# A change to a kernel

A Trainium2 kernel in Tile for eight cores. Each change is traced through the code before it is run; then its result is given, and at the end why.

## The inputs

From the reference program:

~~~python
kernel_name = 'mk_seq_postln_d1_jaxref_r4_702da6'
_drawn_inputs = setup_float32
def setup_float32(seed: int=0):
    np.random.seed(seed)
    _w = jnp.asarray
    def _L0_attn_setup():
        import jax, jax.numpy as jnp
        import numpy as np
        B, T, D = (4, 512, 256)
        def ste_sign(x):
            return jax.lax.stop_gradient(jnp.sign(x) - x) + x
        key = jax.random.key(0)
        kx, kq, kk, kv = jax.random.split(key, 4)
        return {'x': jax.random.normal(kx, (B, T, D), dtype=jnp.float32), 'bv_q': jax.random.normal(kq, (D,), dtype=jnp.float32) * 0.02, 'bv_k': jax.random.normal(kk, (D,), dtype=jnp.float32) * 0.02, 'bv_v': jax.random.normal(kv, (D,), dtype=jnp.float32) * 0.02}
    _L0_attn_in = _L0_attn_setup()
    def _L0_ffn_setup():
        import math
        import jax, jax.numpy as jnp
        import numpy as np
        CAPACITY_FACTOR = 1.25
        key = jax.random.key(0)
        ks = jax.random.split(key, 5)
        B, S, H, F, E = (4, 1024, 256, 256, 32)
        scale_in = 1.0 / math.sqrt(H)
        scale_mid = 1.0 / math.sqrt(F)
        return {'x': jax.random.normal(ks[0], (B, S, H), dtype=jnp.float32), 'w_router': jax.random.normal(ks[1], (H, E), dtype=jnp.float32) * scale_in, 'w_gate': jax.random.normal(ks[2], (E, H, F), dtype=jnp.float32) * scale_in, 'w_up': jax.random.normal(ks[3], (E, H, F), dtype=jnp.float32) * scale_in, 'w_down': jax.random.normal(ks[4], (E, F, H), dtype=jnp.float32) * scale_mid}
    _L0_ffn_in = _L0_ffn_setup()
    _d = {'L0_attn_x': _L0_attn_in['x'], 'L0_attn_bv_q': _L0_attn_in['bv_q'], 'L0_attn_bv_k': _L0_attn_in['bv_k'], 'L0_attn_bv_v': _L0_attn_in['bv_v'], 'L0_ffn_w_router': _L0_ffn_in['w_router'], 'L0_ffn_w_gate': _L0_ffn_in['w_gate'], 'L0_ffn_w_up': _L0_ffn_in['w_up'], 'L0_ffn_w_down': _L0_ffn_in['w_down']}
    _x0 = _d['L0_attn_x']
    _d['L0_attn_x'] = jax.random.normal(jax.random.fold_in(jax.random.key(0), 1), (4, 2048, 256), dtype=_x0.dtype)
    del _x0
    return _d
def setup_float32(seed=0):
    import zlib
    import numpy as np
    out = dict(_drawn_inputs(seed))
    spreads = {}
    factors = {}
    for name, (base, spread) in spreads.items():
        noise = np.random.default_rng([zlib.crc32(name.encode()), seed]).standard_normal(out[name].shape)
        drawn = base * np.exp(spread * noise) if base else spread * noise
        out[name] = jnp.asarray(drawn.astype(out[name].dtype))
    for name, factor in factors.items():
        out[name] = (out[name] * factor).astype(out[name].dtype)
    return out
def setup_inputs():
    return {k: jnp.asarray(v).astype(jnp.bfloat16) for k, v in setup_float32(0).items()}
~~~

## The kernel

This version passes the check below.

~~~python
from concourse import mybir
from concourse.libnrt import PhysicalAddress, get_dma_mask_from_physical, logical_to_physical_core_id
import concourse.bass as bass
G = [list(range(8))]
BF = mybir.dt.bfloat16
F16 = mybir.dt.float16
F32 = mybir.dt.float32
I32 = mybir.dt.int32
U32 = mybir.dt.uint32
ALU = mybir.AluOpType
AF = mybir.ActivationFunctionType
ET = mybir.EngineType
AX = mybir.AxisListType
EPS = 1e-5
MAGIC = 1.5 * 2.0**23
TINY = 2.0**-126
W = 52
NX = 9
NS = 512
NG = 2
ARMS = 512
CAP = 320.0
def input_shard_spec():
    return {"L0_attn_x": (("core_a", "core_b"), None, None)}
def kernel(tc, ins, outs):
    nc = tc.nc
    out = outs[0]
    x = ins["L0_attn_x"]
    bvq, bvk, bvv = ins["L0_attn_bv_q"], ins["L0_attn_bv_k"], ins["L0_attn_bv_v"]
    wr_d = ins["L0_ffn_w_router"]
    with (
        tc.sbuf_pool(name="keep", bufs=1) as keep,
        tc.psum_pool(name="ps", bufs=1) as ps,
    ):
        def bank_y(shape, dt, name):
            return ps.tile(shape, dt, name=name, tag="y", bufs=4)
        def bank_s(shape, dt, name):
            return ps.tile(shape, dt, name=name, tag="s", bufs=3)
        def bank_m(shape, dt, name):
            return ps.tile(shape, dt, name=name, tag="m", bufs=1)
        def kt(shape, dt, name):
            return keep.tile(shape, dt, name=name)
        wts = kt([128, 3, 32, 2, 256], BF, "wts")
        hb = kt([128, 8, 256], BF, "hb")
        logit = kt([128, 8, 32], F32, "logit")
        og = kt([128, 8, 2, 32], BF, "og")
        mx = kt([128, 8, 8], F32, "mx")
        mi = kt([128, 8, 8], U32, "mi")
        pk = kt([128, 40], F32, "pk")
        gpk = kt([128, 8, 40], F32, "gpk")
        slot = kt([128, 8], F32, "slot")
        ident = kt([128, 128], BF, "ident")
        identf = kt([16, 16], F32, "identf")
        ones = kt([128, 128], BF, "ones")
        ustr = kt([128, 128], BF, "ustr")
        usib = kt([128, 128], BF, "usib")
        dif = kt([128, 128], F32, "dif")
        maskb = kt([128, 192], BF, "maskb")
        iot8 = kt([128, 8], F32, "iot8")
        iotp = kt([128, 8], F32, "iotp")
        iot8h = kt([128, 8], F32, "iot8h")
        iote = kt([128, 32], F32, "iote")
        ioteu = kt([128, 32], U32, "ioteu")
        pidc = kt([128, 1], F32, "pidc")
        pc = kt([128, 1], F32, "pc")
        bc = kt([128, 1], F32, "bc")
        wcol = kt([128, 1], F32, "wcol")
        wc2 = kt([128, 1], F32, "wc2")
        sp = kt([128, 4], F32, "sp")
        io16 = kt([128, NS], F16, "io16")
        bef = kt([128, 8], F32, "bef")
        same = kt([128, 8], F32, "same")
        odd = kt([128, 8], F32, "odd")
        rsa = kt([128, 8], F32, "rsa")
        nba = kt([128, 8], F32, "nba")
        zero32 = kt([128, 32], F32, "zero32")
        wr = kt([128, 2, 32], BF, "wr")
        cq = kt([128, 2], F32, "cq")
        bvec = kt([128, 2, 2], BF, "bvec")
        early_cm = tc.sbuf_pool(name="early", bufs=1)
        early = early_cm.__enter__()
        xs = early.tile([128, 16, 256], BF, name="xs")
        vv = early.tile([128, 16, 256], BF, name="vv")
        st = early.tile([128, 2, 2048], BF, name="st")
        qt = early.tile([128, 2, 1024], BF, name="qt")
        mval = early.tile([128, 192], F32, name="mval")
        bvb = early.tile([128, 256], BF, name="bvb")
        xq = early.tile([128, 8, 256], BF, name="xq")
        man = tc.manual_schedule(engines={ET.PE, ET.Activation, ET.DVE, ET.Pool})
        man.__enter__()
        nc.scalar.dma_start(out=bvec[:, 0], in_=bvq[:].rearrange("(h p) -> p h", p=128))
        nc.scalar.dma_start(out=bvec[:, 1], in_=bvk[:].rearrange("(h p) -> p h", p=128))
        nc.gpsimd.dma_start(out=bvb[:], in_=bvv[:].rearrange("(o d) -> o d", o=1).to_broadcast([128, 256]))
        nc.vector.memset(ones[:], 1.0)
        warm = kt([128, 1], F32, "warm")
        nc.vector.memset(warm[:], 0.0)
        epsc = kt([128, 1], F32, "epsc")
        nc.vector.memset(epsc[:], EPS / 4)
        nc.sync.dma_start(out=wr[:], in_=wr_d[:].rearrange("(h p) e -> p h e", p=128))
        nc.scalar.activation(warm[:], warm[:], AF.Sigmoid)
        nc.gpsimd.iota(dif[:], pattern=[[1, 128]], base=0, channel_multiplier=-1, allow_small_or_imprecise_dtypes=True)
        nc.vector.tensor_scalar(ident[:], dif[:], 0.0, None, op0=ALU.is_equal)
        def load_x(c):
            nc.sync.dma_start(
                out=xs[:, 4 * c : 4 * c + 4],
                in_=x[0, 512 * c : 512 * c + 512].rearrange("(k p) d -> p k d", p=128),
            )
        for c in range(4):
            load_x(c)
        apar = nc.scalar.partition_id() & 1
        for c in range(2):
            nc.scalar.dma_start(
                out=xq[:, 4 * c : 4 * c + 4],
                in_=x[0].rearrange("(j a two) d -> two a j d", two=2, a=128)[bass.ds(apar, 1)].rearrange("o a j d -> (o a) j d")[:, 4 * c : 4 * c + 4],
            )
        for e4 in range(8):
            for m, nm in enumerate(("L0_ffn_w_gate", "L0_ffn_w_up", "L0_ffn_w_down")):
                nc.sync.dma_start(
                    out=wts[:, m, 4 * e4 : 4 * e4 + 4],
                    in_=ins[nm][4 * e4 : 4 * e4 + 4].rearrange("e (c p) f -> p e c f", p=128),
                )
        wu = bank_m([128, 128], F32, "wu")
        for _ in range(36):
            nc.tensor.matmul(wu[:], ones[:], ones[:], start=True, stop=True)
        ppid = nc.gpsimd.partition_id()
        vpar = nc.vector.partition_id() & 1
        def iota(t, pattern, mult, base=0):
            nc.gpsimd.iota(t, pattern=pattern, base=base, channel_multiplier=mult, allow_small_or_imprecise_dtypes=True)
        def sign_inplace(o, i, eng=nc.vector):
            eng.tensor_scalar(o, i, -TINY, TINY, op0=ALU.max, op1=ALU.min)
            eng.tensor_scalar(o, o, 1.0 / TINY, None, op0=ALU.mult)
        sgs, tps = {}, {}
        def prep_sign(c):
            sgs[c] = early.tile([128, 4, 256], BF, name="sg", bufs=2)
            sign_inplace(sgs[c][:], xs[:, 4 * c : 4 * c + 4])
        def prep_tr(c):
            tps[c] = [bank_s([128, 4, 128], BF, "tp") for _ in range(2)]
            for h in range(2):
                for k in range(4):
                    nc.tensor.transpose(tps[c][h][:, k], sgs[c][:, k, 128 * h : 128 * h + 128], ident[:])
                o = st[:, h, 512 * c : 512 * c + 512]
                i = tps[c][h][:].rearrange("p k t -> p (k t)")
                if h == 0:
                    nc.scalar.copy(o, i)
                else:
                    nc.vector.tensor_copy(o, i)
        def prep_q(c, h):
            o = qt[:, h, 256 * c : 256 * c + 256]
            par = apar if h == 0 and c < 2 else vpar
            i = st[:, h, 512 * c : 512 * c + 512].rearrange("p (i two) -> p two i", two=2)[:, bass.ds(par, 1)].rearrange("p o i -> p (o i)")
            if h == 0 and c < 2:
                nc.scalar.activation(o, i, AF.Copy, scale=cq[:, h : h + 1])
            else:
                nc.vector.tensor_scalar(o, i, cq[:, h : h + 1], None, op0=ALU.mult)
        def prep_v(c):
            for k in range(4):
                nc.gpsimd.tensor_tensor(vv[:, 4 * c + k], xs[:, 4 * c + k], bvb[:], op=ALU.mult)
        iota(iot8[:], [[1, 8]], 0)
        iota(iotp[:], [[0, 4], [1, 2]], 0)
        iota(mval[:], [[2, 192]], -1, base=-128)
        nc.gpsimd.tensor_copy(pidc[:], iot8[:, bass.ds(ppid, 1)])
        nc.gpsimd.tensor_copy(pc[:], iotp[:, bass.ds(ppid, 1)])
        nc.gpsimd.tensor_scalar(mval[:], mval[:], pc[:], 0.0, op0=ALU.add, op1=ALU.is_lt)
        nc.gpsimd.tensor_scalar(maskb[:], mval[:], -30000.0, None, op0=ALU.mult)
        sign_inplace(bvb[:], bvb[:], nc.gpsimd)
        nc.vector.memset(zero32[:], 0.0)
        nc.vector.tensor_scalar(ustr[:], dif[:], 0.0, None, op0=ALU.is_gt)
        nc.vector.tensor_scalar(identf[:], dif[0:16, 0:16], 0.0, None, op0=ALU.is_equal)
        prep_sign(0)
        prep_sign(1)
        sign_inplace(bvec[:], bvec[:])
        nc.vector.tensor_tensor(cq[:], bvec[:, 0], bvec[:, 1], op=ALU.mult)
        prep_tr(0)
        prep_q(0, 1)
        prep_tr(1)
        prep_q(0, 0)
        prep_q(1, 0)
        prep_q(1, 1)
        prep_v(0)
        prep_v(1)
        def consts():
            iota(iote[:], [[1, 32]], 0)
            iota(ioteu[:], [[1, 32]], 0)
            iota(wcol[:], [[1, 1]], 1)
            iota(sp[:], [[128, 4]], 1)
            iota(iot8h[:], [[1, 4], [0, 2]], 0)
            iota(io16[:], [[1, NS]], 0)
            yield
            yield
            yield
            nc.vector.tensor_scalar(wc2[:], wcol[:], -float(W), -float(W + NS), op0=ALU.mult, op1=ALU.add)
            nc.vector.tensor_scalar(bc[:], pidc[:], pc[:], 0.5, op0=ALU.subtract, op1=ALU.mult)
            nc.vector.tensor_scalar(usib[:], dif[:], pc[:], 0.0, op0=ALU.add, op1=ALU.is_gt)
            nc.vector.tensor_scalar(bef[:], iot8h[:], bc[:], None, op0=ALU.is_lt)
            nc.vector.tensor_scalar(same[:], iot8h[:], bc[:], None, op0=ALU.is_equal)
            nc.vector.tensor_scalar(odd[:], iot8[:], pidc[:], None, op0=ALU.not_equal)
            nc.vector.tensor_tensor(same[:], same[:], odd[:], op=ALU.mult)
        def rstd(mv, n, eps, y, nb):
            eng = nc.gpsimd
            v = keep.tile([128, n], F32, name=f"rv{n}", bufs=2)
            t = keep.tile([128, n], F32, name=f"rt{n}", bufs=2)
            nm = keep.tile([128, n], F32, name=f"rm{n}", bufs=2)
            eng.tensor_scalar(v[:], mv[:, :, 1], eps, None, op0=ALU.add)
            eng.tensor_scalar(nm[:], mv[:, :, 0], -1.0, None, op0=ALU.mult)
            eng.tensor_scalar(y.bitcast(I32), v[:].bitcast(I32), -0.5, 1597463007.0, op0=ALU.mult, op1=ALU.add)
            eng.tensor_scalar(v[:], v[:], -0.5, None, op0=ALU.mult)
            for _ in range(2):
                eng.tensor_tensor(t[:], y, y, op=ALU.mult)
                eng.tensor_tensor(t[:], t[:], v[:], op=ALU.mult)
                eng.tensor_scalar(t[:], t[:], 1.5, None, op0=ALU.add)
                eng.tensor_tensor(y, t[:], y, op=ALU.mult)
            eng.tensor_tensor(nb, nm[:], y, op=ALU.mult)
        def stats(src, mv):
            stt = keep.tile([128, 6], F32, name="bst", bufs=4)
            nc.vector.bn_stats(stt[:], src)
            nc.vector.bn_aggr(mv, stt[:])
        yts = {}
        mvs = {}
        ats = {}
        def qk(g, kb):
            base = 4 * g
            j0 = max(kb // 2, base)
            diag = kb // 2 >= base
            at = early.tile([128, 512], BF, name="at", bufs=4)
            n = 128 * (base + 4 - j0)
            q0 = 128 * j0
            sc = bank_s([128, 512], F32, "sc")
            for h in range(2):
                nc.tensor.matmul(
                    sc[:, 0:n], st[:, h, 128 * kb : 128 * kb + 128], qt[:, h, q0 : q0 + n],
                    start=h == 0, stop=(h == 1 and not diag),
                )
            if diag:
                m0 = 64 if kb % 2 == 0 else 0
                nc.tensor.matmul(sc[:, 0:128], ident[:], maskb[:, m0 : m0 + 128], start=False, stop=True)
            nc.scalar.activation(at[:, 0:n], sc[:, 0:n], AF.Sigmoid, scale=0.25)
            ats[g, kb] = at
        def av(g, kb):
            base = 4 * g
            j0 = max(kb // 2, base)
            if kb == 0:
                yts[g] = [bank_y([128, 2, 256], F32, "yacc") for _ in range(2)]
                mvs[g] = keep.tile([128, 4, 2], F32, name="mv1", bufs=2)
            yt, at = yts[g], ats[g, kb]
            for j in range(j0, base + 4):
                y = yt[(j - base) // 2]
                nc.tensor.matmul(
                    y[:, j % 2], at[:, 128 * (j - j0) : 128 * (j - j0) + 128], vv[:, kb],
                    start=kb == 0 and j % 2 == 0, stop=False, skip_group_check=True,
                )
                if kb == 2 * j + 1:
                    nc.tensor.matmul(y[:, j % 2], ident[:], xq[:, j], start=False, stop=True, skip_group_check=True)
            if kb % 4 == 3 and kb // 2 > base:
                stt = [keep.tile([128, 6], F32, name="bst", bufs=4) for _ in range(2)]
                for jj in range(2):
                    nc.vector.bn_stats(stt[jj][:], yt[(kb // 2 - base) // 2][:, jj])
                for jj in range(2):
                    nc.vector.bn_aggr(mvs[g][:, kb // 2 - base - 1 + jj], stt[jj][:])
        ga = kt([128, 8], F32, "ga")
        gate_ = [None]
        pjl = {}
        dl_ = []
        nos, ois, exs, xts, pts, yTs = {}, {}, {}, {}, {}, {}
        hts = {}
        def normal(g, pr):
            yt, mv = yts[g], mvs[g]
            c = slice(4 * g + 2 * pr, 4 * g + 2 * pr + 2)
            rstd(mv[:, 2 * pr : 2 * pr + 2], 2, EPS, rsa[:, c], nba[:, c])
            for _ in range({(0, 0): 14, (0, 1): 10, (1, 0): 8, (1, 1): 6}[g, pr]):
                yield
            for jj in range(2):
                j = 4 * g + 2 * pr + jj
                if g:
                    if jj:
                        yield
                        yield
                    nc.scalar.activation(hb[:, j], yt[pr][:, jj], AF.Identity, scale=rsa[:, j : j + 1], bias=nba[:, j : j + 1])
                else:
                    nc.vector.tensor_scalar(hb[:, j], yt[pr][:, jj], rsa[:, j : j + 1], nba[:, j : j + 1], op0=ALU.mult, op1=ALU.add)
            yield
        def center(g, pr):
            yt, mv = yts[g], mvs[g]
            if pr == 0:
                hts[g] = keep.tile([128, 4, 2, 128], BF, name="ht", bufs=1)
            ht = hts[g]
            ce = keep.tile([128, 2, 256], BF, name="ce", bufs=2)
            if g and pr:
                yield
            for jj in range(2):
                nc.vector.tensor_scalar(ce[:, jj], yt[pr][:, jj], mv[:, 2 * pr + jj, 0:1], None, op0=ALU.subtract)
                if g and pr and jj == 0:
                    yield
            for _ in range(3 if g and pr else 4):
                yield
            tpb = bank_m([128, 2, 2, 128], BF, "tpb")
            for jj in range(2):
                for h in range(2):
                    nc.tensor.transpose(tpb[:, jj, h], ce[:, jj, 128 * h : 128 * h + 128], ident[:])
            nc.vector.tensor_copy(ht[:, 2 * pr : 2 * pr + 2], tpb[:])
            yield
        def route(g):
            base = 4 * g
            js = slice(base, base + 4)
            ht = hts[g]
            for _ in range(1 + g):
                yield
            lg = bank_m([128, 4, 32], F32, "lg")
            for jj in range(4):
                for h in range(2):
                    nc.tensor.matmul(lg[:, jj], ht[:, jj, h], wr[:, h], start=h == 0, stop=h == 1)
            nc.vector.tensor_copy(logit[:, js], lg[:])
            yield
            for j in range(base, base + 4):
                nc.vector.max(mx[:, j], logit[:, j])
            if g:
                yield
            for j in range(base, base + 4):
                nc.vector.max_index(mi[:, j], mx[:, j], logit[:, j])
            if g:
                yield
            ib = ioteu[:].rearrange("p (o e) -> p o e", o=1).to_broadcast([128, 4, 32])
            mb = mi[:, js, 0:1].to_broadcast([128, 4, 32])
            nc.vector.tensor_tensor(og[:, js, 0], ib, mb, op=ALU.is_equal)
            nc.vector.tensor_tensor(og[:, js, 1], ib, mb, op=ALU.is_gt)
            yield
            yield
            rk = bank_m([128, 5, 2, 32], F32, "rk")
            for jj in range(4):
                j = base + jj
                nc.tensor.matmul(rk[:, 4], ones[:], og[:, j], start=jj == 0, stop=jj == 3, skip_group_check=True)
                nc.tensor.matmul(
                    rk[:, 0:4, 0], ones[:], og[:, j : j + 1, 1].to_broadcast([128, 4, 32]), start=False, stop=False, skip_group_check=True
                )
                if jj < 3:
                    nc.tensor.matmul(
                        rk[:, jj + 1 : 4, 0], ones[:], og[:, j : j + 1, 0].to_broadcast([128, 3 - jj, 32]), start=False, stop=False,
                        skip_group_check=True,
                    )
            nc.tensor.matmul(rk[:, 0:4, 0], ustr[:], og[:, js, 0], start=False, stop=True, skip_group_check=True)
            prod = keep.tile([128, 4, 32], F32, name="prod", bufs=2)
            nc.vector.tensor_tensor(prod[:], rk[:, 0:4, 0], og[:, js, 0], op=ALU.mult)
            nos[g] = no = keep.tile([128, 2, 32], F32, name=f"no{g}")
            nc.vector.tensor_copy(no[:], rk[:, 4])
            nc.vector.tensor_reduce(slot[:, js], prod[:], axis=AX.X, op=ALU.add)
            ois[g] = oi = keep.tile([1, 32], I32, name=f"oi{g}")
            nc.vector.tensor_copy(oi[:], no[0:1, 1])
            yield
        def dispatch(g):
            base = 4 * g
            xt = keep.tile([128, 2, NS + W], BF, name=f"xt{g}", tag="xy", bufs=3)
            nc.gpsimd.memset(xt[:, :, NS:], 0.0)
            pjs = []
            for jj in range(4):
                pj = keep.tile([128, NS], BF, name="pj", bufs=8)
                nc.vector.tensor_scalar(pj[:], io16[:], slot[:, base + jj : base + jj + 1], None, op0=ALU.is_equal)
                pjs.append(pj)
                if jj % 2:
                    yield
            if g:
                dl_.append(1)
                yield
                yield
            pjl[g] = pjs
            xp = [bank_y([128, 512], F32, "xp") for _ in range(2)]
            for jj in range(4):
                for h in range(2):
                    nc.tensor.matmul(xp[h][:], hb[:, base + jj, 128 * h : 128 * h + 128], pjs[jj][:], start=jj == 0, stop=jj == 3)
            nc.vector.tensor_copy(xt[:, 0, 0:NS], xp[0][:])
            if g:
                yield
            nc.scalar.copy(xt[:, 1, 0:NS], xp[1][:])
            xts[g] = xt
            yield
        def extras(g):
            no = nos[g]
            def col(name):
                return keep.tile([128, 32], F32, name=name, bufs=2)
            cnt, off = no[:, 0], no[:, 1]
            t0, nx, ei, ee, s0, s1, vvv = (col(n) for n in ("t0", "nx", "ei", "ee", "s0", "s1", "vvv"))
            es = keep.tile([128, 2], F32, name="es", bufs=2)
            nc.vector.tensor_scalar(t0[:], cnt, 1.0 / W, -(W + 1.0) / (2.0 * W), op0=ALU.mult, op1=ALU.add)
            nc.vector.tensor_scalar(t0[:], t0[:], MAGIC, None, op0=ALU.add)
            yield
            nc.vector.tensor_scalar(nx[:], t0[:], MAGIC, 0.0, op0=ALU.subtract, op1=ALU.max)
            nc.vector.tensor_tensor_scan(ei[:], nx[:], zero32[:], 0.0, op0=ALU.add, op1=ALU.add)
            yield
            nc.vector.tensor_tensor(ee[:], ei[:], nx[:], op=ALU.subtract)
            nc.vector.tensor_scalar(s0[:], ee[:], wcol[:], None, op0=ALU.is_le)
            yield
            nc.vector.scalar_tensor_tensor(s1[:], ei[:], wcol[:], s0[:], op0=ALU.is_gt, op1=ALU.mult)
            nc.vector.scalar_tensor_tensor(t0[:], s1[:], 1.0, iote[:], op0=ALU.mult, op1=ALU.mult, accum_out=es[:, 0:1])
            yield
            nc.vector.tensor_tensor(vvv[:], cnt, off, op=ALU.add)
            nc.vector.scalar_tensor_tensor(vvv[:], ee[:], float(W), vvv[:], op0=ALU.mult, op1=ALU.add)
            yield
            nc.vector.scalar_tensor_tensor(t0[:], vvv[:], wc2[:], s1[:], op0=ALU.add, op1=ALU.mult, accum_out=es[:, 1:2])
            nc.vector.tensor_scalar(es[:, 1:2], es[:, 1:2], float(NS), None, op0=ALU.add)
            for _ in range(6 if g else 4):
                yield
            exp_ = bank_m([1, 2, 16], F32, "exp")
            for q in range(2):
                nc.tensor.matmul(exp_[:, q], es[0:16, q : q + 1], identf[:], start=True, stop=True)
            ex = keep.tile([1, 2, 16], I32, name=f"ex{g}")
            nc.vector.tensor_copy(ex[:], exp_[:])
            exs[g] = ex
        def unsort_prep(g):
            base = 4 * g
            js = slice(base, base + 4)
            hl = keep.tile([128, 2, 4], BF, name="hl", bufs=2)
            nc.vector.tensor_copy(hl[:, 0], slot[:, js])
            nc.vector.tensor_tensor(hl[:, 1], slot[:, js], hl[:, 0], op=ALU.subtract)
            yield
            yield
            srow = keep.tile([128, NS], F16, name="srow", bufs=1)
            sr = bank_m([128, 4, 128], F32, "sr")
            for k in range(4):
                for q in range(2):
                    nc.tensor.matmul(
                        sr[:, k], hl[:, q, k : k + 1].to_broadcast([128, 128]), ident[:], start=q == 0, stop=q == 1
                    )
            nc.scalar.copy(srow[:], sr[:].rearrange("p a b -> p (a b)"))
            pt = late.tile([128, 4, NS], BF, name=f"pt{g}")
            for k in range(4):
                nc.gpsimd.tensor_scalar(pt[:, k], srow[:], sp[:, k : k + 1], None, op0=ALU.is_equal)
            pts[g] = pt
        why = "window starts are prefix sums of token counts, at most 512; experts are at most 31"
        def gate_up(xt, pair):
            m = len(pair)
            gp = bank_s([128, 2, 4, W], F32, "gp")
            for s, (w, o) in enumerate(pair):
                for k in range(2):
                    for f in range(4):
                        nc.tensor.matmul(
                            gp[:, s, f], w[:, f // 2, k, (f % 2) * 128 : (f % 2) * 128 + 128],
                            xt[:, k, bass.ds(o, W)], start=k == 0 and f == 0 and s == 0, stop=k == 1 and f == 3 and s == m - 1,
                            skip_group_check=True,
                        )
            sl = keep.tile([128, 2, 2, W], BF, name="sl", bufs=3)
            hm = keep.tile([128, 2, 2, W], BF, name="hm", bufs=3)
            nc.scalar.activation(sl[:, 0:m], gp[:, 0:m, 0:2], AF.Silu)
            nc.vector.tensor_tensor(hm[:, 0:m], sl[:, 0:m], gp[:, 0:m, 2:4], op=ALU.mult)
            return hm
        def down(g, yT, pair, hm):
            yp = bank_y([128, 2, 2, W], F32, "yp")
            for s, (w, o) in enumerate(pair):
                for hh in range(2):
                    for k in range(2):
                        nc.tensor.matmul(
                            yp[:, s, hh], w[:, 2, k, 128 * hh : 128 * hh + 128], hm[:, s, k],
                            start=k == 0, stop=k == 1,
                        )
            for s, (w, o) in enumerate(pair):
                nc.scalar.copy(yT[:, :, bass.ds(o, W)], yp[:, s])
        def ffn(g):
            xt, oi = xts[g], ois[g]
            yTs[g] = yT = keep.tile([128, 2, NS + W], BF, name=f"yT{g}", tag="xy", bufs=3)
            pend = []
            fetched = []
            def step(pair):
                pend.append((pair, gate_up(xt, pair)))
                if len(pend) > 2:
                    p, hm = pend.pop(0)
                    down(g, yT, p, hm)
            ws = [keep.tile([128, 3, 2, 256], BF, name="wx", bufs=NX) for _ in range(NX)]
            def fetch():
                es_ = nc.values_load_multi_w_load_instructions(
                    exs[g][0:1, 0, 0:NX], engines=[ET.SP], min_val=0, max_val=31, skip_runtime_bounds_check_because=why
                )[1]
                for i in range(NX):
                    for m, nm in enumerate(("L0_ffn_w_gate", "L0_ffn_w_up", "L0_ffn_w_down")):
                        nc.sync.dma_start(
                            out=ws[i][:, m], in_=ins[nm][bass.ds(es_[i], 1)].rearrange("o (c p) f -> p (o c) f", p=128)
                        )
            for grp in range(4):
                _, os_ = nc.values_load_multi_w_load_instructions(
                    oi[0:1, 8 * grp : 8 * grp + 8], engines=[ET.PE, ET.Activation], min_val=0, max_val=NS,
                    skip_runtime_bounds_check_because=why,
                )
                for q in range(4):
                    step([(wts[:, :, 8 * grp + 2 * q + i], os_[2 * q + i]) for i in range(2)])
                    if g in exs and not fetched:
                        fetched.append(1)
                        fetch()
                    yield
            assert fetched
            _, os_ = nc.values_load_multi_w_load_instructions(
                exs[g][0:1, 1, 0:NX], engines=[ET.PE, ET.Activation], min_val=0, max_val=NS,
                skip_runtime_bounds_check_because=why,
            )
            for q in range((NX + 1) // 2):
                step([(ws[i], os_[i]) for i in range(2 * q, min(NX, 2 * q + 2))])
                yield
            for p, hm in pend:
                down(g, yT, p, hm)
            yield
        def gates():
            dl = late.tile([128, 8, 32], F32, name="dl")
            nc.gpsimd.tensor_tensor(dl[:], logit[:], mx[:, :, 0:1].to_broadcast([128, 8, 32]), op=ALU.subtract)
            nc.gpsimd.tensor_tensor(dl[:], dl[:], rsa[:].rearrange("p (j o) -> p j o", o=1).to_broadcast([128, 8, 32]), op=ALU.mult)
            while not dl_:
                yield
            nc.scalar.activation(dl[:], dl[:], AF.Exp)
            nc.scalar.activation(warm[:], warm[:], AF.Silu)
            for _ in range(5):
                yield
            zs = late.tile([128, 8], F32, name="zs")
            gate = late.tile([128, 8], F32, name="gate")
            nc.vector.tensor_reduce(zs[:], dl[:], axis=AX.X, op=ALU.add)
            nc.vector.reciprocal(gate[:], zs[:])
            nc.vector.tensor_scalar(gate[:], gate[:], 0.5, None, op0=ALU.mult)
            gate_[0] = gate
            yield
        def exchange():
            nc.vector.tensor_tensor(pk[:, 8:40], nos[0][:, 0], nos[1][:, 0], op=ALU.add)
            nc.vector.tensor_copy(pk[:, 0:8], mi[:, :, 0])
            with tc.collective(replica_groups=G, shared_outs=[gpk[:]], sems=1) as cc:
                (r1,) = cc.sems
                inc = cc.remote_dma_broadcast_einops(gpk[:], pk[:], remote_sem=r1, repeat="R p f -> S p R f")
                cc.wait_inc(r1, inc, acquire=[gpk[:]])
        ohs_ = []
        def others():
            tb = late.tile([128, 32, 8], F32, name="tb", tag="tb")
            cb = late.tile([128, 32], F32, name="cb")
            ts_ = late.tile([128, 8, 8], F32, name="ts")
            sidx = late.tile([128, 8, 1], F32, name="sidx")
            ohs = late.tile([128, 8, 32], BF, name="ohs")
            nc.gpsimd.tensor_tensor(
                ts_[:], gpk[:, :, 0:8].rearrange("p r j -> p j r"), same[:].rearrange("p (o r) -> p o r", o=1).to_broadcast([128, 8, 8]), op=ALU.mult
            )
            nc.gpsimd.tensor_tensor(
                tb[:], gpk[:, :, 8:40].rearrange("p r e -> p e r"), bef[:].rearrange("p (o r) -> p o r", o=1).to_broadcast([128, 32, 8]), op=ALU.mult
            )
            for _ in range(2):
                yield
            nc.vector.tensor_reduce(sidx[:, :, 0], ts_[:], axis=AX.X, op=ALU.add)
            yield
            nc.vector.tensor_tensor(
                ohs[:], iote[:].rearrange("p (o e) -> p o e", o=1).to_broadcast([128, 8, 32]), sidx[:].to_broadcast([128, 8, 32]), op=ALU.is_equal
            )
            yield
            nc.vector.tensor_reduce(cb[:], tb[:], axis=AX.X, op=ALU.add)
            ohs_.extend((ohs, cb))
            yield
        def capacity():
            while len(ohs_) < 2:
                yield
            ohs, cb = ohs_
            yield
            r2 = bank_s([128, 8, 32], F32, "r2")
            nc.tensor.matmul(r2[:], ustr[:], og[:, :, 0], start=True, stop=False, skip_group_check=True)
            nc.tensor.matmul(r2[:], usib[:], ohs[:], start=False, stop=False, skip_group_check=True)
            for j in range(7):
                for q, o_ in enumerate((og[:, j : j + 1, 0], ohs[:, j : j + 1])):
                    nc.tensor.matmul(
                        r2[:, j + 1 :], ones[:], o_.to_broadcast([128, 7 - j, 32]), start=False, stop=(j == 6 and q == 1),
                        skip_group_check=True,
                    )
            pr8 = late.tile([128, 8, 32], F32, name="pr8", tag="tb")
            nc.vector.tensor_tensor(
                pr8[:], r2[:], cb[:].rearrange("p (o e) -> p o e", o=1).to_broadcast([128, 8, 32]), op=ALU.add
            )
            yield
            nc.vector.tensor_tensor(pr8[:], pr8[:], og[:, :, 0], op=ALU.mult)
            yield
            pos = late.tile([128, 8], F32, name="pos")
            nc.vector.tensor_reduce(pos[:], pr8[:], axis=AX.X, op=ALU.add)
            yield
            while gate_[0] is None:
                yield
            gate = gate_[0]
            nc.vector.scalar_tensor_tensor(ga[:], pos[:], CAP, gate[:], op0=ALU.is_lt, op1=ALU.mult)
            gates_done.append(1)
            yield from gate_slots(0)
            yield from gate_slots(1)
        gates_done = []
        gss = {}
        def gate_slots(g):
            pjs = pjl[g]
            js = slice(4 * g, 4 * g + 4)
            gh = late.tile([128, 2, 4], BF, name="gh", bufs=2)
            nc.vector.tensor_copy(gh[:, 0], ga[:, js])
            nc.vector.tensor_tensor(gh[:, 1], ga[:, js], gh[:, 0], op=ALU.subtract)
            yield
            yield
            gp_ = bank_m([128, 4, 2], F32, "gs")
            for k in range(4):
                for t in range(4):
                    nc.tensor.matmul(gp_[:, k], pjs[t][:, 128 * k : 128 * k + 128], gh[:, :, t], start=t == 0, stop=t == 3)
            gs = late.tile([128, 4], F32, name="gs", bufs=2)
            nc.vector.tensor_reduce(gs[:], gp_[:], axis=AX.X, op=ALU.add)
            gss[g] = gs
            yield
        def finish(g):
            base = 4 * g
            while g not in pts or g not in gss or (g and not ffn_done):
                yield
            yT, pt, gs = yTs[g], pts[g], gss[g]
            ys = late.tile([128, 4, 256], BF, name="ys", bufs=1)
            for h2 in range(2):
                tq = bank_m([128, 2, 2, 128], BF, "tq") if h2 == 0 else bank_s([128, 2, 2, 128], BF, "tq")
                for k in range(2):
                    for h in range(2):
                        nc.tensor.transpose(tq[:, k, h], yT[:, h, 128 * (2 * h2 + k) : 128 * (2 * h2 + k) + 128], ident[:])
                for k in range(2):
                    kk = 2 * h2 + k
                    o, i, a = ys[:, kk], tq[:, k].rearrange("p h t -> p (h t)"), gs[:, kk : kk + 1]
                    if h2 == 0:
                        nc.vector.tensor_scalar(o, i, a, None, op0=ALU.mult)
                    else:
                        nc.scalar.activation(o, i, AF.Copy, scale=a)
            if g:
                nc.scalar.activation(warm[:], warm[:], AF.Sqrt)
            yield
            yield
            mv = late.tile([128, 4, 2], F32, name="mv2", bufs=2)
            rs = late.tile([128, 4], F32, name="rs2", bufs=2)
            nb = late.tile([128, 4], F32, name="nb2", bufs=2)
            fin = [keep.tile([128, 2, 256], BF, name=f"fin{g}{pr}") for pr in range(2)]
            def back(zp, t):
                nc.tensor.matmul(zp, ident[:], hb[:, base + t], start=True, stop=False)
                for k in range(4):
                    nc.tensor.matmul(zp, pt[:, k, 128 * t : 128 * t + 128], ys[:, k], start=False, stop=k == 3)
            def stat2(pr, src):
                stt = [keep.tile([128, 6], F32, name="bst", bufs=4) for _ in range(2)]
                for i in range(2):
                    nc.vector.bn_stats(stt[i][:], src[i])
                for i in range(2):
                    nc.vector.bn_aggr(mv[:, 2 * pr + i], stt[i][:])
            if g == 0:
                zk = keep.tile([128, 2, 256], F32, name="zk", tag="ht", bufs=1)
                zs = []
                for pr in range(2):
                    while pr and not (1 in exs and 1 in pts and 1 in gss):
                        yield
                    zb = bank_m([128, 2, 256], F32, "zp")
                    for i in range(2):
                        back(zb[:, i], 2 * pr + i)
                    if pr == 0:
                        nc.scalar.copy(zk[:], zb[:])
                        zb = zk
                    zs += [zb[:, i] for i in range(2)]
                    yield
                    if pr:
                        stat2(0, zs)
                        yield
                        stat2(1, zs[2:])
                rstd(mv, 4, EPS / 4, rs[:], nb[:])
                for _ in range(5):
                    yield
                for t in range(4):
                    nc.scalar.activation(fin[t // 2][:, t % 2], zs[t], AF.Identity, scale=rs[:, t : t + 1], bias=nb[:, t : t + 1])
                    if t % 2:
                        send(t // 2, fin[t // 2])
                        yield
                return
            for pr in range(2):
                c = slice(2 * pr, 2 * pr + 2)
                zs = [bank_y([128, 256], F32, "zp")[:] for _ in range(2)]
                for i in range(2):
                    back(zs[i], 2 * pr + i)
                stat2(pr, zs)
                nc.scalar.activation(rs[:, c], mv[:, c, 1], AF.Sqrt, bias=epsc[:])
                nc.vector.reciprocal(rs[:, c], rs[:, c])
                nc.vector.scalar_tensor_tensor(nb[:, c], mv[:, c, 0], -1.0, rs[:, c], op0=ALU.mult, op1=ALU.mult)
                for i in range(2):
                    t = 2 * pr + i
                    if i:
                        nc.vector.tensor_scalar(fin[pr][:, i], zs[i], rs[:, t : t + 1], nb[:, t : t + 1], op0=ALU.mult, op1=ALU.add)
                    else:
                        nc.scalar.activation(fin[pr][:, i], zs[i], AF.Identity, scale=rs[:, t : t + 1], bias=nb[:, t : t + 1])
                send(2 + pr, fin[pr])
        ffn_done = []
        ags = []
        def send(pc_, fin):
            ag = ags[pc_]
            for arm in tc.SwitchCoreId([ET.Pool], n=ARMS):
                rank, root = arm.logical % 8, arm.logical - arm.logical % 8
                phys = [logical_to_physical_core_id(root + r, arm.node_id_4, trn_type="TRN2") for r in range(8)]
                assert phys[rank] == arm.pa.phys
                if rank == 0:
                    if pc_ == 0:
                        cc.wait_entry_barrier(synchronizes=[a[:] for a in ags])
                    n = sum(bin(get_dma_mask_from_physical(p, phys[0])).count("1") for p in phys[1:])
                    cc.wait_inc(cc.sems[pc_], n, acquire=[ag[:]])
                else:
                    to = PhysicalAddress.from_phys(phys[0])
                    cc.remote_dma(
                        ag[:, rank - 1], fin[:], remote_sem=cc.sems[pc_], pid=to.pnc, routing_id=arm.pa.rid,
                        dma_engine_mask=get_dma_mask_from_physical(phys[rank], phys[0]),
                    )
            for r in range(8):
                nc.sync.dma_start(
                    out=out[r // 2, 512 * pc_ : 512 * pc_ + 512].rearrange("(j a two) d -> two a j d", two=2, a=128)[r % 2],
                    in_=ag[:, r - 1] if r else fin[:],
                )
        def chain(*gens):
            for gen in gens:
                yield from gen
        def call(f, *a):
            f(*a)
            yield
        items = [(0, kb) for kb in range(8)] + [(1, kb) for kb in range(16)]
        later = {1: (prep_sign, 2), 2: (prep_tr, 2), 3: (prep_sign, 3), 4: (prep_tr, 3)}
        def both(*gens):
            gens = list(gens)
            while gens:
                for gen in list(gens):
                    if next(gen, gens) is gens:
                        gens.remove(gen)
                yield
        def after(n, gen):
            for _ in range(n):
                yield
            yield from gen
        active = []
        def advance():
            for gen in list(active):
                if next(gen, active) is active:
                    active.remove(gen)
        for n in range(len(items) + 2):
            if n < len(items):
                qk(*items[n])
            if n >= 2:
                av(*items[n - 2])
                g, kb = items[n - 2]
                if kb == 8 * g + 3:
                    active.append(center(g, 0))
                    active.append(normal(g, 0))
                if kb == 8 * g + 7:
                    active.append(normal(g, 1))
                    if g == 0:
                        active.append(chain(center(0, 1), route(0), both(dispatch(0), extras(0))))
            if n in later:
                f, c = later[n]
                f(c)
                if f is prep_tr:
                    prep_v(c)
                    prep_q(c, 0)
                    prep_q(c, 1)
            if n == 5:
                active.append(consts())
            if n < len(items) + 1:
                advance()
        nc.scalar.activation(warm[:], warm[:], AF.Silu)
        active.append(chain(center(1, 1), route(1), both(gates(), chain(call(exchange), after(2, others())), after(3, dispatch(1)), after(5, extras(1)))))
        early_cm.__exit__(None, None, None)
        late_cm = tc.sbuf_pool(name="late", bufs=1)
        late = late_cm.__enter__()
        for i in range(4):
            ag = late.tile([128, 7, 2, 256], BF, name=f"ag{i}")
            ags.append(ag)
        active.append(capacity())
        active.append(after(3, unsort_prep(0)))
        advance()
        while 0 not in xts:
            advance()
        for n, _ in enumerate(ffn(0)):
            advance()
            if 16 <= n < 20:
                nc.gpsimd.memset(ags[n - 16][:].bitcast(F32), 0.0)
        while 1 not in xts:
            advance()
        ccm = tc.collective(replica_groups=G, shared_outs=[a[:] for a in ags], sems=4)
        cc = ccm.__enter__()
        active.append(chain(finish(0), finish(1)))
        active.append(after(2, unsort_prep(1)))
        for _ in ffn(1):
            advance()
        ffn_done.append(1)
        while active:
            advance()
        ccm.__exit__(None, None, None)
        man.__exit__(None, None, None)
        late_cm.__exit__(None, None, None)
~~~

## The check

Each version is built for the chip and then run in the instruction-level simulator with its race detector on. The run must end, and the outputs must be finite and agree with the reference within bounds. A version can fail by a data race, a semaphore race, a deadlock, NaN or inf, wrong values, a read of memory that it has not written, or a refusal by the build. The simulator fills memory that was never written with NaN and refuses most reads of bytes that still belong to an earlier tile. Tile gives a tile its slot at its first write; tiles of one tag take their slots in the order in which the code first writes them, while other ready work may be reordered; a deadlock over slots is found when the kernel is built.

## Change 1, to the kernel above

~~~diff
--- before.py
+++ after.py
@@ -266,7 +266,7 @@
             yt, mv = yts[g], mvs[g]
             c = slice(4 * g + 2 * pr, 4 * g + 2 * pr + 2)
             rstd(mv[:, 2 * pr : 2 * pr + 2], 2, EPS, rsa[:, c], nba[:, c])
-            for _ in range({(0, 0): 14, (0, 1): 10, (1, 0): 8, (1, 1): 6}[g, pr]):
+            for _ in range({(0, 0): 18, (0, 1): 13, (1, 0): 8, (1, 1): 6}[g, pr]):
                 yield
             for jj in range(2):
                 j = 4 * g + 2 * pr + jj
@@ -436,7 +436,7 @@
                             skip_group_check=True,
                         )
             sl = keep.tile([128, 2, 2, W], BF, name="sl", bufs=3)
-            hm = keep.tile([128, 2, 2, W], BF, name="hm", bufs=3)
+            hm = keep.tile([128, 2, 2, W], BF, name="hm", bufs=4)
             nc.scalar.activation(sl[:, 0:m], gp[:, 0:m, 0:2], AF.Silu)
             nc.vector.tensor_tensor(hm[:, 0:m], sl[:, 0:m], gp[:, 0:m, 2:4], op=ALU.mult)
             return hm
@@ -458,7 +458,7 @@
             fetched = []
             def step(pair):
                 pend.append((pair, gate_up(xt, pair)))
-                if len(pend) > 2:
+                if len(pend) > 3:
                     p, hm = pend.pop(0)
                     down(g, yT, p, hm)
             ws = [keep.tile([128, 3, 2, 256], BF, name="wx", bufs=NX) for _ in range(NX)]
~~~

### Trace

1. Hunks, in order.
   - `normal`: the yield counts for (0, 0) and (0, 1) go from 14 and 10 to 18 and 13. This moves the DVE reads of `yts[0][pr]` (PSUM tag "y", 4 slots) and the first writes of `hb[:, 0:4]`.
   - `gate_up`: tag `hm` goes from 3 to 4 slots of 2·2·52·2 = 416 bytes per partition.
   - `step`: `down` runs when `pend` holds more than 3 entries instead of more than 2.

2. Where does `normal(0, ·)` now emit? The loop calls `advance()` once for each n from 0 to 24, after the appends.
   - `kb == 8 * g + 3` for g=0 is item 3, so n=5. `normal(0, 0)` has call 1 at n=5; with 18 yields its `tensor_scalar` pair comes on call 19, n=23. Before, it was call 15, n=19.
   - `kb == 8 * g + 7` is item 7, n=9. `normal(0, 1)` has call 1 at n=9; with 13 yields it emits on call 14, n=22. Before, it was call 11, n=19.

3. Where does the reader of `hb` emit? The chain `center(0, 1), route(0), both(dispatch(0), extras(0))` also has call 1 at n=9.
   - `center(0, 1)`: four yields on calls 1 to 4; `tpb` and a yield on call 5.
   - `route(0)`: `range(1 + g)` yields once on call 6; `lg` on call 7; max, index and `og` on call 8; the second of the paired yields on call 9; `rk` through `oi` on call 10.
   - `dispatch(0)`: `pj` 0 and 1 on call 11, `pj` 2 and 3 on call 12. On call 13, with g=0 skipping the `if g:` wait, it emits `bank_y([128, 512], F32, "xp")` twice and the matmuls on `hb[:, base + jj, ...]`.
   - Call 13 is n=21. The old margin was two trips (19 against 21). Now the reader at 21 precedes the writers at 22 and 23.

4. Is there another write of `hb[:, 0:4]` before n=21? `normal` holds the only writes of `hb`, and `normal(1, 0)` starts at n=21 with 8 yields ahead of its own. No line writes any part of `hb` before these eight matmuls. In code order this is a read ahead of the first write.

5. Can the two `xp` tiles get slots at n=21? Tag "y" has `bufs=4`. `yts[0]` took two at n=2 and `yts[1]` took two at n=10 (`kb == 0` of g=1 is item 8). At n=21 `yts[1]` is still accumulating; its last item, 23, comes at n=25. So both `xp` tiles need the slots of `yts[0]`, which are freed only after the last reads: `hb[:, j], yt[pr][:, jj]` in `normal(0, 1)` at n=22 and `normal(0, 0)` at n=23, both on DVE.

6. Can those DVE reads run ahead? `tc.manual_schedule(engines={ET.PE, ET.Activation, ET.DVE, ET.Pool})` appears to hold these engines to the written order. In the same call 13, DVE gets `nc.vector.tensor_copy(xt[:, 0, 0:NS], xp[0][:])`, which depends on the `xp` matmuls. The Trainium skill's TensorE page has DVE strict FIFO and matmuls in program order.
   - PE: the first `xp` matmul waits for a `yacc` release.
   - DVE: the copy of `xp[0]` waits for that matmul.
   - DVE: the `normal` reads that would free the slots stand behind the copy.
   This is a closed cycle, independent of timing. The slot of `hb` itself also comes only with its first write, behind the same copy.

7. Does the deeper `pend` fit its slots? After the fourth `step`, `pend` has 4 entries: four `hm` are live, then `pop(0)` and `down` free the oldest before the fifth `gate_up`. Four slots hold four. `sl` (3) is consumed inside `gate_up`, and `gp` is read there too. The final loop drains 3. Closed.

8. Is the `hm` growth or longer offset lifetime a problem? The growth is 416 bytes per partition. Offsets `o` stay live one pair longer across groups of 8; how many registers PE and ACT have left is not shown, so no finding rests on it.

9. Weighing: the second and third hunks agree with each other. The first puts `dispatch(0)` ahead of `normal(0, ·)`. Two consequences follow: a read of unwritten `hb`, and a slot cycle over tag "y" between PE and DVE. The cycle is certain for the written order and is met while slots are assigned at build, before the simulator could read stale bytes. The forecast is a deadlock found by the build; a complaint about the unwritten read is the alternative.

Verdict before the run: it deadlocks (chance of passing: 3 in 100).

### Result

The version deadlocked.

~~~text
concourse.bass_interp.DeadlockException: Deadlock detected!
Tile xp_680 (needed by I-682, InstMatmult from kernel.py::367) is waiting for a slot of tag 'y' of pool 'ps' (bufs=4); all of that tag's slots are held by yacc_313, yacc_314, yacc_494, yacc_495.
If the tiles on a line above must be live at the same time, raise bufs= for their tag or give some of them another tag.
Core 0, ins I-683, InstMatmult from kernel.py::367 deadlocked waiting for instruction I-682, InstMatmult from kernel.py::367 to start in instruction I-683
Core 0, ins I-684, InstMatmult from kernel.py::367 deadlocked waiting for instruction I-683, InstMatmult from kernel.py::367 to start in instruction I-684
Core 0, ins I-687, InstMatmult from kernel.py::367 deadlocked waiting for instruction I-686, InstMatmult from kernels/tile_own_5
~~~

## Trying a fix

Steps 2, 3, 5 and 6 found this. `xp_680` is the first `xp` tile of `dispatch(0)`; the holders `yacc_313`, `yacc_314` are `yts[0]` and `yacc_494`, `yacc_495` are `yts[1]`. Counts 18 and 13 are the fault; the repair tried here puts both `normal(0, ·)` emissions before call 13.

~~~diff
--- before.py
+++ after.py
@@ -267,5 +267,5 @@
             c = slice(4 * g + 2 * pr, 4 * g + 2 * pr + 2)
             rstd(mv[:, 2 * pr : 2 * pr + 2], 2, EPS, rsa[:, c], nba[:, c])
-            for _ in range({(0, 0): 18, (0, 1): 13, (1, 0): 8, (1, 1): 6}[g, pr]):
+            for _ in range({(0, 0): 15, (0, 1): 11, (1, 0): 8, (1, 1): 6}[g, pr]):
                 yield
             for jj in range(2):
~~~

With 15 and 11 both pairs emit at n=20, one trip later than originally and one before the `xp` tiles at n=21, so `hb` is written and two slots of tag `y` are freed. The deeper `pend` stays, with four `hm` slots. Counted tiles come to about 212192 of about 212,800 bytes per partition, which fits narrowly. At the extras, Activation holds about 15 offsets instead of 13; registers are the main remaining risk, a moderate one. Chance of passing: 87 in 100.

The patched version passed the check.

The pass confirms that with 15 and 11 `dispatch(0)` gets its slots, and that the tile space and the offsets suffice; it proves no hunk alone, and the patched version was not run on a chip. The patch cures the fault for the check. It gives up three of four added trips for (0, 0) and two of three for (0, 1). By the order of `active`, 16 and 12 would still emit both normals before the chain at n=21; that was not run.

## Why change 1 failed

Of the deciding rules, that slots are taken at first write comes from the check's text. The fixed engine order is read from `tc.manual_schedule`, which no printed text describes, and the part of the DVE copy of `xp[0]` is inferred from the code. The kernel before change 1 was protected by 14 and 10, both giving n=19.

On a chip. The build stops while the instructions are being ordered, so no program exists and nothing reaches a chip.

The trace in hindsight. The forecast was right. Steps 3, 5 and 6 decided it. Step 5 is loose in one place: of the two tiles of `yts[1]` only the second accumulates until n=25. The first gets its last matmul at n=21 and is held for its later reads in `center(1, 0)` and `normal(1, 0)`, so the conclusion stands.

Step 6 rests partly on a guess, marked by "appears to hold", about `tc.manual_schedule`; the stalled PE queue in the message is consistent with it.

The second fault, reading `hb` before its first write (steps 4 and 9), was not run to, since the build stopped first. The patched version lacks it: its normals write `hb[:, 0:4]` at n=20. The `hm` depth closed in step 7 is left unchanged by the repair and passed there.

To carry over. When yield counts in interleaved generators of a manually scheduled kernel change, recount the trip on which each last reader of a full tag's tiles is emitted against the trip that first writes the next tile of that tag; within one trip, compare the order in which the generators are advanced. Do the same for each writer of a shared buffer against its reader.
